# A change to a kernel

A Trainium2 kernel in raw Bass. Each change is traced through the code before it is run; then its result is given, and at the end why.

## The inputs

The reference program's inputs, by name, type and shape:

~~~text
L0_attn_X: float32 [8, 512, 128]
L0_attn_W_in: float32 [128, 4096]
L0_attn_b_in: float32 [4096]
L0_attn_W_out: float32 [1024, 128]
L0_attn_b_out: float32 [128]
L0_ffn_W1: float32 [8, 128, 512]
L0_ffn_b1: float32 [8, 512]
L0_ffn_W2: float32 [8, 512, 128]
L0_ffn_b2: float32 [8, 128]
L0_ffn_Wr: float32 [128, 8]
L0_ffn_br: float32 [8]
L1_attn_W_q: float32 [128, 128]
L1_attn_b_q: float32 [128]
L1_attn_W_k: float32 [128, 128]
L1_attn_b_k: float32 [128]
L1_attn_W_v: float32 [128, 128]
L1_attn_b_v: float32 [128]
L1_attn_W_o: float32 [128, 128]
L1_attn_b_o: float32 [128]
L1_ffn_w_router: float32 [128]
L1_ffn_w_block: float32 [128, 128]
~~~

## The kernel

This version passes the check below. Parts that the changes do not touch are left out, as marked.

~~~python
from contextlib import ExitStack
import numpy as np
import concourse.bass as bass
from concourse import mybir
ALU = mybir.AluOpType
ACT = mybir.ActivationFunctionType
AX = mybir.AxisListType
F32 = mybir.dt.float32
F32R = mybir.dt.float32r
P = 128
B, T, D = 8, 512, 128
NC = T // P
H0, E0 = 16, 64
PAIRS = H0 // 2
QUADS = H0 // 4
ATT_EPS = 1e-4
LN_EPS = 1e-5
NE, FF = 8, 512
NF = FF // P
TOP_K = 2
H1, E1 = 16, 8
LIN_EPS = 1e-6
KEEP = T * 3 // 4
N_QUAD, N_V, N_OUT = 8, 2 * NC, 2
N_BATCH = QUADS * N_QUAD + N_V + N_OUT
def build(nc, a, out):
    def scratch(name, shape):
        return nc.dram_tensor(name, shape, F32, kind="Internal").ap()
    xnT = scratch("xnT", (B, P, T))
    x1 = scratch("x1", (B, P, NC, D))
    dsum = scratch("head_sums", (QUADS, 2, 2, T))
    drec = scratch("head_recips", (QUADS, 2, 2, T))
    build_first_norm(nc, a, xnT)
    build_attention(nc, a, xnT, x1, dsum, drec)
    build_rest(nc, a, x1, out)
def build_first_norm(nc, a, xnT):
    with ExitStack() as ctx:
        def sb(name, shape):
            return ctx.enter_context(nc.sbuf_tensor(name, shape, F32))
        def sem(name):
            return ctx.enter_context(nc.semaphore(name))
        x = sb("x0", [P, B * NC, D])
        ident = sb("ident0", [P, P])
        holder = sb("holder", [P, 1])
        stats = sb("stats", [P, 2, NC, 6])
        mv = sb("mv", [P, 2, NC, 2])
        std = sb("std", [P, 2, NC])
        rstd = sb("rstd", [P, 2, NC])
        xn = sb("xn", [P, 2, NC, D])
        xT = sb("xT", [P, 2, T])
        tp = ctx.enter_context(nc.psum_tensor("tp0", [P, 2, T], F32))
        s_ident = sem("s_ident")
        s_x0 = [sem("s_x0_first"), sem("s_x0_second")]
        s_stats = sem("s_stats")
        s_mv = sem("s_mv")
        s_std = sem("s_std")
        s_rstd = sem("s_rstd")
        s_xn = sem("s_xn")
        s_tp = sem("s_tp")
        s_xT = sem("s_xT")
        s_out = [sem("s_xT_out0"), sem("s_xT_out1")]
        block = ctx.enter_context(nc.Block())
        X = a["X"].rearrange("(n p) d -> p n d", p=P)
        HALF = B * NC // 2
        @block.sync
        def _(sp):
            sp.dma_start(x[:, 0:HALF, :], X[:, 0:HALF, :]).then_inc(s_x0[0], 16)
            sp.dma_start(x[:, HALF:, :], X[:, HALF:, :]).then_inc(s_x0[1], 16)
            sp.dma_start(ident[:, :], a["c_ident"]).then_inc(s_ident, 16)
            with sp.Fori(0, B // 2) as h:
                for u in range(2):
                    sp.wait_ge(s_xT, 2 * h + u + 1)
                    sp.dma_start(xnT[bass.ds(2 * h + u, 1)].rearrange("o p t -> p (o t)"), xT[:, u, :]).then_inc(s_out[u], 16)
            for u in range(2):
                sp.wait_ge(s_out[u], 16 * B // 2)
        @block.vector
        def _(dve):
            def norm(b, u):
                if not isinstance(b, int):
                    dve.wait_ge(s_tp, b - 1)
                layernorm_stats(nc, dve, x, b, stats[:, u], mv[:, u], b, s_stats, s_mv, holder[:, :])
                layernorm_apply(nc, dve, x, b, xn[:, u], mv[:, u], std[:, u], rstd[:, u], b, s_std, s_rstd, s_xn)
            dve.wait_ge(s_x0[0], 16)
            for u in range(2):
                norm(u, u)
            dve.wait_ge(s_x0[1], 16)
            with dve.Fori(1, B // 2) as h:
                for u in range(2):
                    norm(2 * h + u, u)
        @block.scalar
        def _(act):
            def turned(b, u):
                root(nc, act, std[:, u, :], mv[:, u], b, s_mv, s_std)
                act.wait_ge(s_tp, b + 1)
                if not isinstance(b, int):
                    act.wait_ge(s_out[u], 8 * (b - u))
                nc.scalar.copy(xT[:, u, :], tp[:, u, :]).then_inc(s_xT, 1)
            for u in range(2):
                turned(u, u)
            with act.Fori(1, B // 2) as h:
                for u in range(2):
                    turned(2 * h + u, u)
        @block.tensor
        def _(pe):
            def turn(b, u):
                pe.wait_ge(s_xn, NC * (b + 1))
                if not isinstance(b, int):
                    pe.wait_ge(s_xT, b - 1)
                for c in range(NC):
                    m = nc.tensor.transpose(tp[:, u, c * P:(c + 1) * P], xn[:, u, c, :], ident[:, :])
                m.then_inc(s_tp, 1)
            pe.wait_ge(s_ident, 16)
            for u in range(2):
                turn(u, u)
            with pe.Fori(1, B // 2) as h:
                for u in range(2):
                    turn(2 * h + u, u)
def product(nc, out, lhsT, rhs, start=True, stop=True):
    for i, (u, v) in enumerate(((0, 0), (1, 0), (0, 1))):
        m = nc.tensor.matmul(out, lhsT[u], rhs[v], start=start and i == 0, stop=stop and i == 2)
    return m
def build_attention(nc, a, xnT, x1, dsum, drec):
    with ExitStack() as ctx:
        def sb(name, shape, dt=F32):
            return ctx.enter_context(nc.sbuf_tensor(name, shape, dt))
        def psum(name, shape):
            return ctx.enter_context(nc.psum_tensor(name, shape, F32))
        def sem(name):
            return ctx.enter_context(nc.semaphore(name))
        xf = sb("xf", [P, T])
        xs = [sb("xh", [P, T], F32R), sb("xl", [P, T], F32R)]
        wqkg = [sb("wqkg_h", [P, PAIRS, 3, P], F32R), sb("wqkg_l", [P, PAIRS, 3, P], F32R)]
        wv = [sb("wv_h", [P, H0 * E0], F32R), sb("wv_l", [P, H0 * E0], F32R)]
        wout = sb("wout", [P, PAIRS, D])
        bqkg = sb("bqkg", [P, PAIRS, 3])
        bv = sb("bv", [P, H0 * E0])
        bout = sb("bout", [P, 1])
        ident = sb("ident1", [P, P])
        nsel = sb("nsel", [P, 2, P])
        qk = sb("qk", [P, 2, T])
        sq = sb("sq", [P, 2, 2, T])
        zero = sb("zero", [P, 1])
        query = sb("query", [P, 4, T])
        key = sb("key", [P, 4, T])
        gT = sb("gT", [P, PAIRS, T])
        hT = sb("hT", [P, PAIRS, T])
        vt = sb("vt", [P, NC, PAIRS, 3, E0])
        w = sb("w", [P, 2, 4, NC, T])
        srow = sb("srow", [P, 2, T])
        ssum = sb("ssum", [P, 2 * 2 * T // P])
        srec = sb("srec", [P, 2 * 2 * T // P])
        oT = sb("oT", [P, T])
        xc = sb("xc", [P, NC, D])
        pj = psum("pj", [P, 2, T])
        sc = psum("sc", [P, 2, 2, T])
        av = psum("av", [P, 2, T])
        s_w_in = sem("s_w_in")
        s_in = sem("s_in")
        s_wsplit = sem("s_wsplit")
        s_ones = sem("s_ones")
        s_xf = sem("s_xf")
        s_xs = sem("s_xs")
        s_pj = sem("s_pj")
        s_pj_free = sem("s_pj_free")
# ... lines 165 to 174 left out
        s_sum_out = sem("s_sum_out")
# ... lines 176 to 180 left out
        s_hT = sem("s_hT")
        s_xc = sem("s_xc")
        s_x1_out = sem("s_x1_out")
        N_IN = 6
        def qkg_base(b, q):
            if isinstance(b, int) and b == 0 and q < 2:
                return q * N_QUAD
            after = ((N_QUAD - N_OUT) - N_QUAD, N_QUAD - N_OUT, 2 * N_QUAD + N_V - N_OUT, 3 * N_QUAD + N_V)[q]
            if isinstance(b, int) and b == 0 and q == 2:
                after += N_OUT
            return b * N_BATCH + after
        def norm_base(b, q):
            if q == 2 and not (isinstance(b, int) and b == 0):
                return qkg_base(b, q) + 6 + N_OUT
            return qkg_base(b, q) + 6
        def v_base(b):
            return norm_base(b, 1) + 2
        def out_base(b):
            if isinstance(b, int) and b == B - 1:
                return norm_base(b, 3) + 2
            return qkg_base(b + 1, 2) + 6
        def later(b, q, n):
            return b + (q + n) // QUADS, (q + n) % QUADS
        block = ctx.enter_context(nc.Block())
        @block.sync
        def _(sp):
            n = PAIRS * 3 * P
            staged = w[:, 1].rearrange("p u c t -> p (u c t)")
            sp.dma_start(staged[:, 0:n], a["W_qkg"].rearrange("p g i e -> p (g i e)")).then_inc(s_w_in, 16)
            sp.dma_start(staged[:, n:n + H0 * E0], a["W_v"]).then_inc(s_w_in, 16)
            def load_xf(b):
                sp.dma_start(xf[:, :], xnT[bass.ds(b, 1)].rearrange("o p t -> p (o t)")).then_inc(s_xf, 16)
            load_xf(0)
            sp.dma_start(bqkg[:, :, :], a["b_qkg"]).then_inc(s_in, 16)
            sp.dma_start(nsel[:, :, :], a["c_nsel"]).then_inc(s_in, 16)
            sp.dma_start(bv[:, :], a["b_v"].partition_broadcast(P)).then_inc(s_in, 16)
            sp.dma_start(wout[:, :, :], a["W_out"].rearrange("(g p) d -> p g d", p=P)).then_inc(s_in, 16)
            sp.dma_start(bout[:, :], a["b_out"].rearrange("(p o) -> p o", o=1)).then_inc(s_in, 16)
            sp.dma_start(ident[:, :], a["c_ident"]).then_inc(s_in, 16)
            def load_xc(b):
                sp.dma_start(xc[:, :, :], a["X"][bass.ds(b * T, T), :].rearrange("(c p) d -> p c d", p=P)).then_inc(s_xc, 16)
            load_xc(0)
            def normalizer(b, q):
                j = b * QUADS + q
                sp.wait_ge(s_srow, 4 * (j + 1))
                sp.dma_start(dsum[q:q + 1, :, 0, :], srow[64:65, :, :]).then_inc(s_sum_out, 16)
                sp.dma_start(dsum[q:q + 1, :, 1, :], srow[0:1, :, :]).then_inc(s_sum_out, 16)
                sp.wait_ge(s_sum_out, 32 * (j + 1))
                sp.dma_start(ssum[:, :], dsum[q].rearrange("g v t -> (g v t)").rearrange("(p k) -> p k", p=P)).then_inc(s_sum_in, 16)
                sp.wait_ge(s_rec, j + 1)
                sp.dma_start(drec[q].rearrange("g v t -> (g v t)").rearrange("(p k) -> p k", p=P), srec[:, :]).then_inc(s_rec_out, 16)
                sp.wait_ge(s_rec_out, 16 * (j + 1))
                for v in range(2):
                    sp.dma_start(hT[64 * v:64 * v + 64, 2 * q:2 * q + 2, :],
                                 drec[q, :, v, :].partition_broadcast(64)).then_inc(s_bc, 16)
            def store_x1(b):
                sp.wait_ge(s_pj_free, out_base(b) + 2)
                sp.dma_start(x1[bass.ds(b, 1)].rearrange("o p c d -> p (o c) d"), xc[:, :, :]).then_inc(s_x1_out, 16)
                sp.wait_ge(s_x1_out, 16 * (b + 1))
            with sp.Fori(0, B - 1) as b:
                sp.wait_ge(s_xs, 2 * b + 2)
                load_xf(b + 1)
                for q in range(QUADS):
                    normalizer(b, q)
                store_x1(b)
                load_xc(b + 1)
            for q in range(QUADS):
                normalizer(B - 1, q)
            store_x1(B - 1)
        @block.gpsimd
        def _(pool):
            nc.gpsimd.memset(query[:, :, :], 0.0).then_inc(s_ones, 1)
            nc.gpsimd.memset(key[:, :, :], 0.0).then_inc(s_ones, 1)
            nc.gpsimd.memset(vt[:, :, :, 1, :], 1.0).then_inc(s_ones, 1)
            pool.wait_ge(s_ones, 3)
            nc.gpsimd.memset(query[96:97, :, :], 1.0).then_inc(s_ones, 1)
            pool.wait_ge(s_ones, 4)
            nc.gpsimd.memset(key[64:65, :, :], 1.0).then_inc(s_ones, 1)
            pool.wait_ge(s_ones, 5)
            nc.gpsimd.memset(zero[:, :], 0.0).then_inc(s_ones, 1)
            pool.wait_ge(s_ones, 6)
            def split_x(b):
                pool.wait_ge(s_xf, 16 * (b + 1))
                if not isinstance(b, int):
                    pool.wait_ge(s_pj, qkg_base(b - 1, 3) + 6)
                nc.gpsimd.tensor_tensor(xs[0][:, :], xf[:, :], zero[:, 0:1].to_broadcast([P, T]), ALU.add).then_inc(s_xs, 1)
                pool.wait_ge(s_xs, 2 * b + 1)
                nc.gpsimd.tensor_tensor(xs[1][:, :], xf[:, :], xs[0][:, :].bitcast(F32), ALU.subtract).then_inc(s_xs, 1)
            def squares(b, q):
                for r in range(2):
                    for i in range(2):
                        pool.wait_ge(s_pj_free, qkg_base(b, q) + 3 * r + i + 1)
                        nc.gpsimd.tensor_tensor(sq[:, r, i, :], qk[:, i, :], qk[:, i, :], ALU.mult).then_inc(s_sq, 1)
            split_x(0)
            squares(0, 0)
            squares(0, 1)
            squares(0, 2)
            with pool.Fori(0, B - 1) as b:
                squares(b, 3)
                split_x(b + 1)
                for q in range(3):
                    squares(b + 1, q)
            squares(B - 1, 3)
        @block.tensor
        def _(pe):
            pe.wait_ge(s_wsplit, 4)
            def bank_free(n):
                if not isinstance(n, int) or n >= 2:
                    pe.wait_ge(s_pj_free, n - 1)
            def values(b):
                n = v_base(b)
                for c in range(NC):
                    for h in range(2):
                        bank_free(n + 2 * c + h)
                        product(nc, pj[:, h, :], [x[:, c * P:(c + 1) * P] for x in xs],
                                [v[:, h * T:(h + 1) * T] for v in wv]).then_inc(s_pj, 1)
            def projections(b, q, r):
                n = qkg_base(b, q)
                if q == 0:
                    pe.wait_ge(s_xs, 2 * b + 2)
                for i in range(3):
                    bank_free(n + 3 * r + i)
                    product(nc, pj[:, (3 * r + i) % 2, :], [m[:, 2 * q + r, i, :] for m in wqkg],
                            [x[:, :] for x in xs]).then_inc(s_pj, 1)
            def sums_of_squares(b, q):
                n = norm_base(b, q)
                for r in range(2):
                    g = (b * QUADS + q) * 2 + r
                    bank_free(n + r)
                    pe.wait_ge(s_sq, 2 * g + 2)
                    nc.tensor.matmul(pj[:, r, :], nsel[:, 0, :], sq[:, r, 0, :], start=True, stop=False)
                    nc.tensor.matmul(pj[:, r, :], nsel[:, 1, :], sq[:, r, 1, :],
                                     start=False, stop=True).then_inc(s_pj, 1)
# ... lines 314 to 325 left out
            def weighted_values(b, q, u):
                n = (b * QUADS + q) * 4 + u
                pe.wait_ge(s_w, n + 1)
                pe.wait_ge(s_av_free, n + 1)
                for c in range(NC):
                    lhsT = vt[:, c, 2 * q + u // 2, u % 2:u % 2 + 2, :].rearrange("p i e -> p (i e)")
                    m = nc.tensor.matmul(av[:, u % 2, :], lhsT, w[:, q % 2, u, c, :], start=(c == 0), stop=(c == NC - 1))
                m.then_inc(s_av, 1)
            def output(b):
# ... lines 335 to 347 left out
            def body(b, q, first=False, last=False):
# ... lines 349 to 361 left out
                    weighted_values(*last_quad, 2)
                if ends:
                    turn_output(b - 1)
                if not last:
                    sums_of_squares(*next_quad)
                if not first:
                    weighted_values(*last_quad, 3)
                if q == 0:
                    values(b)
            projections(0, 0, 0)
            projections(0, 0, 1)
            pe.wait_ge(s_in, 16 * N_IN)
            sums_of_squares(0, 0)
# ... lines 375 to 388 left out
        def _(dve):
            def bank_out(n):
                dve.wait_ge(s_pj, n + 1)
            def values(b):
                n = v_base(b)
                for c in range(NC):
                    for h in range(2):
                        bank_out(n + 2 * c + h)
                        nc.vector.tensor_tensor(vt[:, c, 4 * h:4 * h + 4, 0:3:2, :],
                                                pj[:, h, :].rearrange("p (g v e) -> p g v e", v=2, e=E0),
                                                bv[:, h * T:(h + 1) * T].rearrange("p (g v e) -> p g v e", v=2, e=E0),
                                                ALU.add).then_inc(s_pj_free, 1)
            def projections(b, q, r):
                n = qkg_base(b, q)
                j = b * QUADS + q
# ... lines 404 to 421 left out
            def sums_of_squares(b, q):
                n = norm_base(b, q)
                for r in range(2):
                    u = 2 * r
                    bank_out(n + r)
                    for v in range(2):
                        nc.vector.tensor_copy(query[64:65, u + v, :], pj[32 * v:32 * v + 1, r, :])
                    nc.vector.tensor_copy(key[96:97, u, :], pj[64:65, r, :])
                    nc.vector.tensor_copy(key[96:97, u + 1, :], pj[96:97, r, :]).then_inc(s_pj_free, 1)
# ... lines 431 to 436 left out
            def weighted_values(b, q, u):
                j = b * QUADS + q
                n = j * 4 + u
                lo, row = (0, 64) if u % 2 == 0 else (64, 0)
                g = 2 * q + u // 2
                dve.wait_ge(s_av, n + 1)
                if u == 0 and (not isinstance(j, int) or j >= 1):
                    dve.wait_ge(s_sum_out, 32 * j)
                nc.vector.tensor_copy(srow[row:row + 1, u // 2, :], av[row:row + 1, u % 2, :]).then_inc(s_srow, 1)
                dve.wait_ge(s_pj_free, qkg_base(b, q) + 3 * (u // 2) + 3)
                nc.vector.tensor_tensor(gT[lo:lo + 64, g, :], av[lo:lo + 64, u % 2, :], gT[lo:lo + 64, g, :],
                                        ALU.mult).then_inc(s_av_free, 1)
# ... lines 449 to 460 left out
            def output(b):
                n = out_base(b)
                bank_out(n)
                nc.vector.tensor_scalar(oT[:, :], pj[:, 0, :], bout[:, 0:1], None, ALU.add).then_inc(s_pj_free, 1)
            def add_output(b):
                n = out_base(b)
                bank_out(n + 1)
                dve.wait_ge(s_xc, 16 * (b + 1))
                nc.vector.tensor_tensor(xc[:, :, :], xc[:, :, :], pj[:, 1, :].rearrange("p (c d) -> p c d", c=NC),
                                        ALU.add).then_inc(s_pj_free, 1)
            def body(b, q, done=2, last=False):
                distances(b, q, 0)
                if done >= 2:
                    reciprocals(*later(b, q, -2))
                for u in range(1, 4):
                    distances(b, q, u)
# ... lines 477 to 483 left out
                    normalize(*later(b, q, -2))
                if done >= 1:
                    weighted_values(*last_quad, 1)
                if not last:
                    projections(*next_quad, 1)
                if ends:
                    output(b - 1)
                if done >= 1:
                    weighted_values(*last_quad, 2)
                if ends:
                    add_output(b - 1)
                if not last:
                    sums_of_squares(*next_quad)
                if done >= 1:
                    weighted_values(*last_quad, 3)
                if q == 0:
                    values(b)
            dve.wait_ge(s_w_in, 32)
            n = 0
            for k, (hi, lo) in enumerate((wqkg, wv)):
                size = (PAIRS * 3 * P, H0 * E0)[k]
# ... lines 505 to 513 left out
                nc.vector.memset(av[:, u, :], 0.0).then_inc(s_av_free, 1)
            dve.wait_ge(s_in, 16 * N_IN)
            dve.wait_ge(s_ones, 5)
            projections(0, 0, 0)
            projections(0, 0, 1)
            sums_of_squares(0, 0)
            body(0, 0, done=0)
# ... lines 521 to 535 left out
            add_output(B - 1)
        @block.scalar
        def _(act):
            def weights(j, slot):
                for u in range(4):
                    act.wait_ge(s_d2, 2 * (j * 4 + u + 1))
                    nc.scalar.activation(w[:, slot, u, :, :], w[:, slot, u, :, :], ACT.Sqrt).then_inc(s_sqrt, 1)
                def ln(u):
                    act.wait_ge(s_sqrt, j * 4 + u + 1)
                    nc.scalar.activation(w[:, slot, u, :, :], w[:, slot, u, :, :], ACT.Ln, bias=ATT_EPS).then_inc(s_ln, 1)
                nc.scalar.preload_act_table_set("natural_log_exp_and_others")
                ln(0)
                for u in range(4):
                    if u < 3:
                        ln(u + 1)
                    act.wait_ge(s_ln, j * 4 + u + 1)
                    nc.scalar.activation(w[:, slot, u, :, :], w[:, slot, u, :, :], ACT.Exp, scale=-2.0).then_inc(s_w, 1)
            with act.Fori(0, B * QUADS // 2) as h:
                for slot in range(2):
                    weights(2 * h + slot, slot)
def layernorm_stats(nc, dve, x, b, stats, mv, n, s_stats, s_mv, holder):
    nc.vector.memset(holder, 0.0)
    for c in range(NC):
        nc.vector.bn_stats(stats[:, c, :], chunk(x, b, c)).then_inc(s_stats, 1)
    dve.wait_ge(s_stats, NC * (n + 1))
    nc.vector.memset(holder, 0.0)
    for c in range(NC):
        nc.vector.bn_aggr(mv[:, c, :], stats[:, c, :]).then_inc(s_mv, 1)
def layernorm_apply(nc, dve, x, b, xn, mv, std, rstd, n, s_std, s_rstd, s_xn):
    dve.wait_ge(s_std, n + 1)
    nc.vector.reciprocal(rstd, std).then_inc(s_rstd, 1)
    dve.wait_ge(s_rstd, n + 1)
    for c in range(NC):
        nc.vector.tensor_scalar(xn[:, c, :], chunk(x, b, c), mv[:, c, 0:1], rstd[:, c:c + 1],
                                ALU.subtract, ALU.mult).then_inc(s_xn, 1)
def root(nc, act, std, mv, n, s_mv, s_std):
    act.wait_ge(s_mv, NC * (n + 1))
    nc.scalar.activation(std, mv[:, :, 1], ACT.Sqrt, bias=LN_EPS).then_inc(s_std, 1)
def chunk(x, b, c):
    return x[:, bass.ds(b * NC + c, 1), :].rearrange("p o d -> p (o d)")
def build_rest(nc, a, x1, out):
    with ExitStack() as ctx:
        def sb(name, shape, dt=F32):
            return ctx.enter_context(nc.sbuf_tensor(name, shape, dt))
        def psum(name, shape):
            return ctx.enter_context(nc.psum_tensor(name, shape, F32))
        x = sb("x", [P, B * NC, D])
        ident = sb("ident", [P, P])
        w1 = sb("w1", [P, NE, FF])
        w1s = [sb("w1_h", [P, NE, FF], F32R), sb("w1_l", [P, NE, FF], F32R)]
        w2 = sb("w2", [P, NE * NF, D])
# ... lines 587 to 602 left out
        holder = sb("holder2", [P, 1])
# ... lines 604 to 619 left out
        xs = [sb("xs_h", [P, T], F32R), sb("xs_l", [P, T], F32R)]
# ... lines 621 to 645 left out
        rb = psum("rb", [P, 2, T])
        ta = psum("ta", [P, T])
        tb = psum("tb", [P, 2, T])
        names = """in_x in_front in_w1 in_w2 in_tail ones2 w1s chain_f chain_t
                 stats_f mv_f std_f rstd_f xn_f turn_f xT_f logits exp rw_next rwT_ps rwT xs rb z hr hm y yT yT_ps
                 stats_t mv_t std_t rstd_t xn_t turn_t xT_t qT_ps qT kv_ps kv kvm_ps kvm nd_ps o1 o1T_ps o1T y1_ps
                 score_col score_ps blk gel res out_dma""".split()
        S = {n: ctx.enter_context(nc.semaphore("s_" + n)) for n in names}
        NU = NE * NF
        front_loads = [
            (ident[:, :], a["c_ident"]), (wr[:, :], a["Wr"]), (br[:, :], a["br"].partition_broadcast(P)),
            (etri[:, :, :], a["c_etri"]), (b1[:, :], a["b1"]), (b2[:, :], a["b2"]),
# ... lines 658 to 665 left out
        N_F = 13
        N_T = 13
# ... lines 668 to 674 left out
        block = ctx.enter_context(nc.Block())
        @block.sync
        def _(sp):
            sp.dma_start(x[:, 0:NC, :], x1[0]).then_inc(S["in_x"], 16)
            for dst, src in front_loads:
                sp.dma_start(dst, src).then_inc(S["in_front"], 16)
            for e in range(NE):
                sp.dma_start(w1[:, e, :], a["W1"][e]).then_inc(S["in_w1"], 16)
                sp.wait_ge(S["in_w1"], 16 * (e + 1))
                if e == 0:
                    sp.dma_start(w2[:, :, :], a["W2"].rearrange("e (k p) d -> p (e k) d", p=P)).then_inc(S["in_w2"], 16)
            sp.dma_start(x[:, NC:, :].rearrange("p (b c) d -> p b c d", c=NC),
                         x1[1:].rearrange("b p c d -> p b c d")).then_inc(S["in_x"], 16)
            for dst, src in tail_loads:
                sp.dma_start(dst, src).then_inc(S["in_tail"], 16)
            with sp.Fori(0, B) as b:
                sp.wait_ge(S["res"], b + 1)
                sp.dma_start(out[bass.ds(b, 1)].rearrange("o (c p) d -> p (o c) d", p=P), res[:, :, :]).then_inc(S["out_dma"], 16)
            sp.wait_ge(S["out_dma"], 16 * B + 1)
        @block.gpsimd
        def _(pool):
            nc.gpsimd.memset(kv[:, :, 2 * D:2 * D + 1], 1.0).then_inc(S["ones2"], 1)
            nc.gpsimd.memset(res[:, :, :], 0.0).then_inc(S["out_dma"], 1)
        @block.scalar
        def _(act):
            def root_f(f):
                root(nc, act, std_f[:, :], mv_f, f, S["mv_f"], S["std_f"])
# ... lines 702 to 780 left out
        def _(pe):
# ... lines 782 to 863 left out
            def batch(b, tail=True, front=True):
# ... lines 865 to 873 left out
                for k in range(NU):
# ... lines 875 to 910 left out
                    if k % NF == 0 and k // NF + 1 < NE:
                        spread(b, k // NF + 1)
                    pe.wait_ge(S["hm"], b * NU + k + 1)
                    if isinstance(b, int) and b == 0 and k == 0:
                        pe.wait_ge(S["in_w2"], 16)
                    m = nc.tensor.matmul(y[:, :], w2[:, k, :], hm[:, k % 2, :], start=False, stop=(k == NU - 1))
                    if k + 2 < NU:
                        hidden(b, k + 2)
# ... lines 919 to 940 left out
        def _(dve):
            V = nc.vector
# ... lines 943 to 951 left out
            def lf(f, ins):
                link("chain_f", N_F, f, ins)
# ... lines 954 to 981 left out
                V.tensor_copy(xs[0][:, :], xT_f[:, :]).then_inc(S["xs"], 1)
                dve.wait_ge(S["rw_next"], f + 1)
                V.tensor_copy(rw[:, :, :], rw_next[:, :, :]).then_inc(S["xs"], 1)
                dve.wait_ge(S["xs"], 3 * f + 2)
                V.tensor_tensor(xs[1][:, :], xT_f[:, :], xs[0][:, :].bitcast(F32), ALU.subtract).then_inc(S["xs"], 1)
# ... lines 987 to 1044 left out
                    ins = V.scalar_tensor_tensor(res[:, c, :], gel[:, c, :], keep[:, 0, c:c + 1], res[:, c, :], ALU.mult, ALU.add)
                ins.then_inc(S["res"], 1)
            def split_w1(e):
                dve.wait_ge(S["in_w1"], 16 * (e + 1))
                V.tensor_copy(w1s[0][:, e, :], w1[:, e, :]).then_inc(S["w1s"], 1)
                dve.wait_ge(S["w1s"], 2 * e + 1)
                V.tensor_tensor(w1s[1][:, e, :], w1[:, e, :], w1s[0][:, e, :].bitcast(F32), ALU.subtract).then_inc(S["w1s"], 1)
            def batch(b, tail=True, front=True):
                t, f = b - 1, b + 1
                for k in range(NU):
# ... lines 1055 to 1101 left out
                    if isinstance(b, int) and b == 0 and k % NF == 1 and k // NF + 2 < NE:
                        split_w1(k // NF + 2)
                    if isinstance(b, int) and b == 0 and k == 2:
                        dve.wait_ge(S["in_x"], 32)
                    n = b * NU + k
                    if k % NF == 0:
                        dve.wait_ge(S["rb"], b * NE + k // NF + 1)
# ... lines 1109 to 1159 left out
def kernel(**inputs):
# ... lines 1161 to 1183 left out
    a = {k: nc.dram_tensor(f"in_{k}", v.shape, F32, kind="ExternalInput").ap() for k, v in arrays.items()}
    out = nc.dram_tensor("out", (B, T, D), F32, kind="ExternalOutput").ap()
# ... lines 1186 to 1189 left out
~~~

## The check

Each version is built for the chip and then run in the instruction-level simulator with its race detector on. The run must end, and the outputs must be finite and agree with the reference within bounds. A version can fail by a data race, a semaphore race, a deadlock, NaN or inf, wrong values, a read of memory that it has not written, or a refusal by the build. The simulator fills memory that was never written with NaN and refuses most reads of bytes that still belong to an earlier tile.

## Change 1, to the kernel above

~~~diff
--- before.py
+++ after.py
@@ -21,105 +21,21 @@
 H1, E1 = 16, 8
 LIN_EPS = 1e-6
 KEEP = T * 3 // 4
-N_QUAD, N_V, N_OUT = 8, 2 * NC, 2
-N_BATCH = QUADS * N_QUAD + N_V + N_OUT
+N_QKG, N_SUM, N_V, N_OUT, N_TURN = 6, 2, 2 * NC, 2, 2
+N_BATCH = QUADS * (N_QKG + N_SUM) + N_V + N_OUT + N_TURN
 def build(nc, a, out):
     def scratch(name, shape):
         return nc.dram_tensor(name, shape, F32, kind="Internal").ap()
-    xnT = scratch("xnT", (B, P, T))
     x1 = scratch("x1", (B, P, NC, D))
     dsum = scratch("head_sums", (QUADS, 2, 2, T))
     drec = scratch("head_recips", (QUADS, 2, 2, T))
-    build_first_norm(nc, a, xnT)
-    build_attention(nc, a, xnT, x1, dsum, drec)
+    build_attention(nc, a, x1, dsum, drec)
     build_rest(nc, a, x1, out)
-def build_first_norm(nc, a, xnT):
-    with ExitStack() as ctx:
-        def sb(name, shape):
-            return ctx.enter_context(nc.sbuf_tensor(name, shape, F32))
-        def sem(name):
-            return ctx.enter_context(nc.semaphore(name))
-        x = sb("x0", [P, B * NC, D])
-        ident = sb("ident0", [P, P])
-        holder = sb("holder", [P, 1])
-        stats = sb("stats", [P, 2, NC, 6])
-        mv = sb("mv", [P, 2, NC, 2])
-        std = sb("std", [P, 2, NC])
-        rstd = sb("rstd", [P, 2, NC])
-        xn = sb("xn", [P, 2, NC, D])
-        xT = sb("xT", [P, 2, T])
-        tp = ctx.enter_context(nc.psum_tensor("tp0", [P, 2, T], F32))
-        s_ident = sem("s_ident")
-        s_x0 = [sem("s_x0_first"), sem("s_x0_second")]
-        s_stats = sem("s_stats")
-        s_mv = sem("s_mv")
-        s_std = sem("s_std")
-        s_rstd = sem("s_rstd")
-        s_xn = sem("s_xn")
-        s_tp = sem("s_tp")
-        s_xT = sem("s_xT")
-        s_out = [sem("s_xT_out0"), sem("s_xT_out1")]
-        block = ctx.enter_context(nc.Block())
-        X = a["X"].rearrange("(n p) d -> p n d", p=P)
-        HALF = B * NC // 2
-        @block.sync
-        def _(sp):
-            sp.dma_start(x[:, 0:HALF, :], X[:, 0:HALF, :]).then_inc(s_x0[0], 16)
-            sp.dma_start(x[:, HALF:, :], X[:, HALF:, :]).then_inc(s_x0[1], 16)
-            sp.dma_start(ident[:, :], a["c_ident"]).then_inc(s_ident, 16)
-            with sp.Fori(0, B // 2) as h:
-                for u in range(2):
-                    sp.wait_ge(s_xT, 2 * h + u + 1)
-                    sp.dma_start(xnT[bass.ds(2 * h + u, 1)].rearrange("o p t -> p (o t)"), xT[:, u, :]).then_inc(s_out[u], 16)
-            for u in range(2):
-                sp.wait_ge(s_out[u], 16 * B // 2)
-        @block.vector
-        def _(dve):
-            def norm(b, u):
-                if not isinstance(b, int):
-                    dve.wait_ge(s_tp, b - 1)
-                layernorm_stats(nc, dve, x, b, stats[:, u], mv[:, u], b, s_stats, s_mv, holder[:, :])
-                layernorm_apply(nc, dve, x, b, xn[:, u], mv[:, u], std[:, u], rstd[:, u], b, s_std, s_rstd, s_xn)
-            dve.wait_ge(s_x0[0], 16)
-            for u in range(2):
-                norm(u, u)
-            dve.wait_ge(s_x0[1], 16)
-            with dve.Fori(1, B // 2) as h:
-                for u in range(2):
-                    norm(2 * h + u, u)
-        @block.scalar
-        def _(act):
-            def turned(b, u):
-                root(nc, act, std[:, u, :], mv[:, u], b, s_mv, s_std)
-                act.wait_ge(s_tp, b + 1)
-                if not isinstance(b, int):
-                    act.wait_ge(s_out[u], 8 * (b - u))
-                nc.scalar.copy(xT[:, u, :], tp[:, u, :]).then_inc(s_xT, 1)
-            for u in range(2):
-                turned(u, u)
-            with act.Fori(1, B // 2) as h:
-                for u in range(2):
-                    turned(2 * h + u, u)
-        @block.tensor
-        def _(pe):
-            def turn(b, u):
-                pe.wait_ge(s_xn, NC * (b + 1))
-                if not isinstance(b, int):
-                    pe.wait_ge(s_xT, b - 1)
-                for c in range(NC):
-                    m = nc.tensor.transpose(tp[:, u, c * P:(c + 1) * P], xn[:, u, c, :], ident[:, :])
-                m.then_inc(s_tp, 1)
-            pe.wait_ge(s_ident, 16)
-            for u in range(2):
-                turn(u, u)
-            with pe.Fori(1, B // 2) as h:
-                for u in range(2):
-                    turn(2 * h + u, u)
 def product(nc, out, lhsT, rhs, start=True, stop=True):
     for i, (u, v) in enumerate(((0, 0), (1, 0), (0, 1))):
         m = nc.tensor.matmul(out, lhsT[u], rhs[v], start=start and i == 0, stop=stop and i == 2)
     return m
-def build_attention(nc, a, xnT, x1, dsum, drec):
+def build_attention(nc, a, x1, dsum, drec):
     with ExitStack() as ctx:
         def sb(name, shape, dt=F32):
             return ctx.enter_context(nc.sbuf_tensor(name, shape, dt))
@@ -127,7 +43,13 @@
             return ctx.enter_context(nc.psum_tensor(name, shape, F32))
         def sem(name):
             return ctx.enter_context(nc.semaphore(name))
-        xf = sb("xf", [P, T])
+        xa = sb("xa", [P, NC, D])
+        stats = sb("stats", [P, NC, 6])
+        mv = sb("mv", [P, NC, 2])
+        std = sb("std", [P, NC])
+        rstd = sb("rstd", [P, NC])
+        holder = sb("holder", [P, 1])
+        xn = sb("xn", [P, NC, D])
         xs = [sb("xh", [P, T], F32R), sb("xl", [P, T], F32R)]
         wqkg = [sb("wqkg_h", [P, PAIRS, 3, P], F32R), sb("wqkg_l", [P, PAIRS, 3, P], F32R)]
         wv = [sb("wv_h", [P, H0 * E0], F32R), sb("wv_l", [P, H0 * E0], F32R)]
@@ -139,12 +61,11 @@
         nsel = sb("nsel", [P, 2, P])
         qk = sb("qk", [P, 2, T])
         sq = sb("sq", [P, 2, 2, T])
-        zero = sb("zero", [P, 1])
         query = sb("query", [P, 4, T])
         key = sb("key", [P, 4, T])
         gT = sb("gT", [P, PAIRS, T])
         hT = sb("hT", [P, PAIRS, T])
-        vt = sb("vt", [P, NC, PAIRS, 3, E0])
+        vt = sb("vt", [P, NC, PAIRS, 2 * E0 + 32])
         w = sb("w", [P, 2, 4, NC, T])
         srow = sb("srow", [P, 2, T])
         ssum = sb("ssum", [P, 2 * 2 * T // P])
@@ -156,9 +77,15 @@
         av = psum("av", [P, 2, T])
         s_w_in = sem("s_w_in")
         s_in = sem("s_in")
+        s_ident = sem("s_ident")
         s_wsplit = sem("s_wsplit")
         s_ones = sem("s_ones")
-        s_xf = sem("s_xf")
+        s_xa = sem("s_xa")
+        s_stats = sem("s_stats")
+        s_mv = sem("s_mv")
+        s_std = sem("s_std")
+        s_rstd = sem("s_rstd")
+        s_xn = sem("s_xn")
         s_xs = sem("s_xs")
         s_pj = sem("s_pj")
         s_pj_free = sem("s_pj_free")
@@ -181,50 +108,54 @@
         s_hT = sem("s_hT")
         s_xc = sem("s_xc")
         s_x1_out = sem("s_x1_out")
-        N_IN = 6
+        N_IN = 5
         def qkg_base(b, q):
-            if isinstance(b, int) and b == 0 and q < 2:
-                return q * N_QUAD
-            after = ((N_QUAD - N_OUT) - N_QUAD, N_QUAD - N_OUT, 2 * N_QUAD + N_V - N_OUT, 3 * N_QUAD + N_V)[q]
-            if isinstance(b, int) and b == 0 and q == 2:
-                after += N_OUT
-            return b * N_BATCH + after
+            n = (0, N_QKG + N_SUM, 2 * (N_QKG + N_SUM) + N_V, 3 * (N_QKG + N_SUM) + N_V + N_OUT)[q]
+            if isinstance(b, int) and b == 0 and q < 3:
+                n += N_TURN
+            return b * N_BATCH + n
         def norm_base(b, q):
+            between = 0
             if q == 2 and not (isinstance(b, int) and b == 0):
-                return qkg_base(b, q) + 6 + N_OUT
-            return qkg_base(b, q) + 6
+                between = N_OUT
+            if q == 3 and not (isinstance(b, int) and b == B - 1):
+                between = N_TURN
+            return qkg_base(b, q) + N_QKG + between
         def v_base(b):
-            return norm_base(b, 1) + 2
+            return norm_base(b, 1) + N_SUM
         def out_base(b):
             if isinstance(b, int) and b == B - 1:
-                return norm_base(b, 3) + 2
-            return qkg_base(b + 1, 2) + 6
+                return norm_base(b, 3) + N_SUM
+            return qkg_base(b + 1, 2) + N_QKG
+        def turn_base(b):
+            if isinstance(b, int) and b == 0:
+                return 0
+            return qkg_base(b - 1, 3) + N_QKG
         def later(b, q, n):
             return b + (q + n) // QUADS, (q + n) % QUADS
         block = ctx.enter_context(nc.Block())
         @block.sync
         def _(sp):
+            X = a["X"].rearrange("(b c p) d -> b p c d", c=NC, p=P)
+            def load_x(tile, b, sem):
+                sp.dma_start(tile[:, :, :], X[bass.ds(b, 1)].rearrange("o p c d -> p (o c) d")).then_inc(sem, 16)
+            load_x(xa, 0, s_xa)
+            sp.dma_start(ident[:, :], a["c_ident"]).then_inc(s_ident, 16)
             n = PAIRS * 3 * P
             staged = w[:, 1].rearrange("p u c t -> p (u c t)")
             sp.dma_start(staged[:, 0:n], a["W_qkg"].rearrange("p g i e -> p (g i e)")).then_inc(s_w_in, 16)
             sp.dma_start(staged[:, n:n + H0 * E0], a["W_v"]).then_inc(s_w_in, 16)
-            def load_xf(b):
-                sp.dma_start(xf[:, :], xnT[bass.ds(b, 1)].rearrange("o p t -> p (o t)")).then_inc(s_xf, 16)
-            load_xf(0)
             sp.dma_start(bqkg[:, :, :], a["b_qkg"]).then_inc(s_in, 16)
             sp.dma_start(nsel[:, :, :], a["c_nsel"]).then_inc(s_in, 16)
             sp.dma_start(bv[:, :], a["b_v"].partition_broadcast(P)).then_inc(s_in, 16)
             sp.dma_start(wout[:, :, :], a["W_out"].rearrange("(g p) d -> p g d", p=P)).then_inc(s_in, 16)
             sp.dma_start(bout[:, :], a["b_out"].rearrange("(p o) -> p o", o=1)).then_inc(s_in, 16)
-            sp.dma_start(ident[:, :], a["c_ident"]).then_inc(s_in, 16)
-            def load_xc(b):
-                sp.dma_start(xc[:, :, :], a["X"][bass.ds(b * T, T), :].rearrange("(c p) d -> p c d", p=P)).then_inc(s_xc, 16)
-            load_xc(0)
+            load_x(xc, 0, s_xc)
             def normalizer(b, q):
                 j = b * QUADS + q
                 sp.wait_ge(s_srow, 4 * (j + 1))
                 sp.dma_start(dsum[q:q + 1, :, 0, :], srow[64:65, :, :]).then_inc(s_sum_out, 16)
-                sp.dma_start(dsum[q:q + 1, :, 1, :], srow[0:1, :, :]).then_inc(s_sum_out, 16)
+                sp.dma_start(dsum[q:q + 1, :, 1, :], srow[32:33, :, :]).then_inc(s_sum_out, 16)
                 sp.wait_ge(s_sum_out, 32 * (j + 1))
                 sp.dma_start(ssum[:, :], dsum[q].rearrange("g v t -> (g v t)").rearrange("(p k) -> p k", p=P)).then_inc(s_sum_in, 16)
                 sp.wait_ge(s_rec, j + 1)
@@ -238,12 +169,12 @@
                 sp.dma_start(x1[bass.ds(b, 1)].rearrange("o p c d -> p (o c) d"), xc[:, :, :]).then_inc(s_x1_out, 16)
                 sp.wait_ge(s_x1_out, 16 * (b + 1))
             with sp.Fori(0, B - 1) as b:
-                sp.wait_ge(s_xs, 2 * b + 2)
-                load_xf(b + 1)
+                sp.wait_ge(s_xn, NC * (b + 1))
+                load_x(xa, b + 1, s_xa)
                 for q in range(QUADS):
                     normalizer(b, q)
                 store_x1(b)
-                load_xc(b + 1)
+                load_x(xc, b + 1, s_xc)
             for q in range(QUADS):
                 normalizer(B - 1, q)
             store_x1(B - 1)
@@ -251,42 +182,38 @@
         def _(pool):
             nc.gpsimd.memset(query[:, :, :], 0.0).then_inc(s_ones, 1)
             nc.gpsimd.memset(key[:, :, :], 0.0).then_inc(s_ones, 1)
-            nc.gpsimd.memset(vt[:, :, :, 1, :], 1.0).then_inc(s_ones, 1)
+            nc.gpsimd.memset(vt[:, :, :, E0:E0 + 32], 1.0).then_inc(s_ones, 1)
             pool.wait_ge(s_ones, 3)
             nc.gpsimd.memset(query[96:97, :, :], 1.0).then_inc(s_ones, 1)
             pool.wait_ge(s_ones, 4)
             nc.gpsimd.memset(key[64:65, :, :], 1.0).then_inc(s_ones, 1)
             pool.wait_ge(s_ones, 5)
-            nc.gpsimd.memset(zero[:, :], 0.0).then_inc(s_ones, 1)
-            pool.wait_ge(s_ones, 6)
-            def split_x(b):
-                pool.wait_ge(s_xf, 16 * (b + 1))
-                if not isinstance(b, int):
-                    pool.wait_ge(s_pj, qkg_base(b - 1, 3) + 6)
-                nc.gpsimd.tensor_tensor(xs[0][:, :], xf[:, :], zero[:, 0:1].to_broadcast([P, T]), ALU.add).then_inc(s_xs, 1)
-                pool.wait_ge(s_xs, 2 * b + 1)
-                nc.gpsimd.tensor_tensor(xs[1][:, :], xf[:, :], xs[0][:, :].bitcast(F32), ALU.subtract).then_inc(s_xs, 1)
             def squares(b, q):
                 for r in range(2):
                     for i in range(2):
                         pool.wait_ge(s_pj_free, qkg_base(b, q) + 3 * r + i + 1)
                         nc.gpsimd.tensor_tensor(sq[:, r, i, :], qk[:, i, :], qk[:, i, :], ALU.mult).then_inc(s_sq, 1)
-            split_x(0)
             squares(0, 0)
             squares(0, 1)
             squares(0, 2)
             with pool.Fori(0, B - 1) as b:
                 squares(b, 3)
-                split_x(b + 1)
                 for q in range(3):
                     squares(b + 1, q)
             squares(B - 1, 3)
         @block.tensor
         def _(pe):
-            pe.wait_ge(s_wsplit, 4)
             def bank_free(n):
                 if not isinstance(n, int) or n >= 2:
                     pe.wait_ge(s_pj_free, n - 1)
+            def turn(b):
+                n = turn_base(b)
+                pe.wait_ge(s_xn, NC * (b + 1))
+                for h in range(2):
+                    bank_free(n + h)
+                    for c in range(2 * h, 2 * h + 2):
+                        m = nc.tensor.transpose(pj[:, h, c % 2 * P:(c % 2 + 1) * P], xn[:, c, :], ident[:, :])
+                    m.then_inc(s_pj, 1)
             def values(b):
                 n = v_base(b)
                 for c in range(NC):
@@ -297,7 +224,7 @@
             def projections(b, q, r):
                 n = qkg_base(b, q)
                 if q == 0:
-                    pe.wait_ge(s_xs, 2 * b + 2)
+                    pe.wait_ge(s_pj_free, turn_base(b) + 2)
                 for i in range(3):
                     bank_free(n + 3 * r + i)
                     product(nc, pj[:, (3 * r + i) % 2, :], [m[:, 2 * q + r, i, :] for m in wqkg],
@@ -328,7 +255,7 @@
                 pe.wait_ge(s_w, n + 1)
                 pe.wait_ge(s_av_free, n + 1)
                 for c in range(NC):
-                    lhsT = vt[:, c, 2 * q + u // 2, u % 2:u % 2 + 2, :].rearrange("p i e -> p (i e)")
+                    lhsT = vt[:, c, 2 * q + u // 2, 32 * (u % 2):32 * (u % 2) + P]
                     m = nc.tensor.matmul(av[:, u % 2, :], lhsT, w[:, q % 2, u, c, :], start=(c == 0), stop=(c == NC - 1))
                 m.then_inc(s_av, 1)
             def output(b):
@@ -362,12 +289,17 @@
                     weighted_values(*last_quad, 2)
                 if ends:
                     turn_output(b - 1)
+                if q == 2 and not (isinstance(b, int) and b == B - 1):
+                    turn(b + 1)
                 if not last:
                     sums_of_squares(*next_quad)
                 if not first:
                     weighted_values(*last_quad, 3)
                 if q == 0:
                     values(b)
+            pe.wait_ge(s_ident, 16)
+            turn(0)
+            pe.wait_ge(s_wsplit, 4)
             projections(0, 0, 0)
             projections(0, 0, 1)
             pe.wait_ge(s_in, 16 * N_IN)
@@ -389,15 +321,33 @@
         def _(dve):
             def bank_out(n):
                 dve.wait_ge(s_pj, n + 1)
+            def norm_stats(b):
+                dve.wait_ge(s_xa, 16 * (b + 1))
+                layernorm_stats(nc, dve, xa, 0, stats, mv, b, s_stats, s_mv, holder[:, :])
+            def norm_apply(b):
+                layernorm_apply(nc, dve, xa, 0, xn, mv, std[:, :], rstd[:, :], b, s_std, s_rstd, s_xn)
+            def turned(b):
+                n = turn_base(b)
+                for h in range(2):
+                    bank_out(n + h)
+                    half = slice(h * T // 2, (h + 1) * T // 2)
+                    nc.vector.tensor_copy(xs[0][:, half], pj[:, h, 0:T // 2]).then_inc(s_xs, 1)
+                    dve.wait_ge(s_xs, 2 * b + h + 1)
+                    nc.vector.tensor_tensor(xs[1][:, half], pj[:, h, 0:T // 2], xs[0][:, half].bitcast(F32),
+                                            ALU.subtract).then_inc(s_pj_free, 1)
             def values(b):
                 n = v_base(b)
                 for c in range(NC):
                     for h in range(2):
                         bank_out(n + 2 * c + h)
-                        nc.vector.tensor_tensor(vt[:, c, 4 * h:4 * h + 4, 0:3:2, :],
-                                                pj[:, h, :].rearrange("p (g v e) -> p g v e", v=2, e=E0),
-                                                bv[:, h * T:(h + 1) * T].rearrange("p (g v e) -> p g v e", v=2, e=E0),
-                                                ALU.add).then_inc(s_pj_free, 1)
+                        heads = "p (g v e) -> p g v e"
+                        vpair = vt[:, c, 4 * h:4 * h + 4, :]
+                        for v in range(2):
+                            m = nc.vector.tensor_tensor(vpair[:, :, v * (E0 + 32):v * (E0 + 32) + E0],
+                                                        pj[:, h, :].rearrange(heads, v=2, e=E0)[:, :, v, :],
+                                                        bv[:, h * T:(h + 1) * T].rearrange(heads, v=2, e=E0)[:, :, v, :],
+                                                        ALU.add)
+                        m.then_inc(s_pj_free, 1)
             def projections(b, q, r):
                 n = qkg_base(b, q)
                 j = b * QUADS + q
@@ -437,7 +387,7 @@
             def weighted_values(b, q, u):
                 j = b * QUADS + q
                 n = j * 4 + u
-                lo, row = (0, 64) if u % 2 == 0 else (64, 0)
+                lo, row = (0, 64) if u % 2 == 0 else (64, 32)
                 g = 2 * q + u // 2
                 dve.wait_ge(s_av, n + 1)
                 if u == 0 and (not isinstance(j, int) or j >= 1):
@@ -469,7 +419,10 @@
                 nc.vector.tensor_tensor(xc[:, :, :], xc[:, :, :], pj[:, 1, :].rearrange("p (c d) -> p c d", c=NC),
                                         ALU.add).then_inc(s_pj_free, 1)
             def body(b, q, done=2, last=False):
+                normed = q == 2 and not (isinstance(b, int) and b == B - 1)
                 distances(b, q, 0)
+                if normed:
+                    norm_stats(b + 1)
                 if done >= 2:
                     reciprocals(*later(b, q, -2))
                 for u in range(1, 4):
@@ -484,6 +437,8 @@
                     normalize(*later(b, q, -2))
                 if done >= 1:
                     weighted_values(*last_quad, 1)
+                if normed:
+                    norm_apply(b + 1)
                 if not last:
                     projections(*next_quad, 1)
                 if ends:
@@ -492,12 +447,16 @@
                     weighted_values(*last_quad, 2)
                 if ends:
                     add_output(b - 1)
+                if normed:
+                    turned(b + 1)
                 if not last:
                     sums_of_squares(*next_quad)
                 if done >= 1:
                     weighted_values(*last_quad, 3)
                 if q == 0:
                     values(b)
+            norm_stats(0)
+            norm_apply(0)
             dve.wait_ge(s_w_in, 32)
             n = 0
             for k, (hi, lo) in enumerate((wqkg, wv)):
@@ -514,6 +473,7 @@
                 nc.vector.memset(av[:, u, :], 0.0).then_inc(s_av_free, 1)
             dve.wait_ge(s_in, 16 * N_IN)
             dve.wait_ge(s_ones, 5)
+            turned(0)
             projections(0, 0, 0)
             projections(0, 0, 1)
             sums_of_squares(0, 0)
@@ -536,13 +496,16 @@
             add_output(B - 1)
         @block.scalar
         def _(act):
-            def weights(j, slot):
+            def weights(b, q):
+                j, slot = b * QUADS + q, q % 2
                 for u in range(4):
                     act.wait_ge(s_d2, 2 * (j * 4 + u + 1))
                     nc.scalar.activation(w[:, slot, u, :, :], w[:, slot, u, :, :], ACT.Sqrt).then_inc(s_sqrt, 1)
                 def ln(u):
                     act.wait_ge(s_sqrt, j * 4 + u + 1)
                     nc.scalar.activation(w[:, slot, u, :, :], w[:, slot, u, :, :], ACT.Ln, bias=ATT_EPS).then_inc(s_ln, 1)
+                if q == 2 and not (isinstance(b, int) and b == B - 1):
+                    root(nc, act, std[:, :], mv, b + 1, s_mv, s_std)
                 nc.scalar.preload_act_table_set("natural_log_exp_and_others")
                 ln(0)
                 for u in range(4):
@@ -550,9 +513,12 @@
                         ln(u + 1)
                     act.wait_ge(s_ln, j * 4 + u + 1)
                     nc.scalar.activation(w[:, slot, u, :, :], w[:, slot, u, :, :], ACT.Exp, scale=-2.0).then_inc(s_w, 1)
-            with act.Fori(0, B * QUADS // 2) as h:
-                for slot in range(2):
-                    weights(2 * h + slot, slot)
+            root(nc, act, std[:, :], mv, 0, s_mv, s_std)
+            with act.Fori(0, B - 1) as b:
+                for q in range(QUADS):
+                    weights(b, q)
+            for q in range(QUADS):
+                weights(B - 1, q)
 def layernorm_stats(nc, dve, x, b, stats, mv, n, s_stats, s_mv, holder):
     nc.vector.memset(holder, 0.0)
     for c in range(NC):
@@ -646,11 +612,13 @@
         rb = psum("rb", [P, 2, T])
         ta = psum("ta", [P, T])
         tb = psum("tb", [P, 2, T])
-        names = """in_x in_front in_w1 in_w2 in_tail ones2 w1s chain_f chain_t
+        names = """in_x in_front in_tail ones2 w1s chain_f chain_t
                  stats_f mv_f std_f rstd_f xn_f turn_f xT_f logits exp rw_next rwT_ps rwT xs rb z hr hm y yT yT_ps
                  stats_t mv_t std_t rstd_t xn_t turn_t xT_t qT_ps qT kv_ps kv kvm_ps kvm nd_ps o1 o1T_ps o1T y1_ps
                  score_col score_ps blk gel res out_dma""".split()
         S = {n: ctx.enter_context(nc.semaphore("s_" + n)) for n in names}
+        in_w1 = [ctx.enter_context(nc.semaphore(f"s_in_w1_{e}")) for e in range(NE)]
+        in_w2 = [ctx.enter_context(nc.semaphore(f"s_in_w2_{e}")) for e in range(NE)]
         NU = NE * NF
         front_loads = [
             (ident[:, :], a["c_ident"]), (wr[:, :], a["Wr"]), (br[:, :], a["br"].partition_broadcast(P)),
@@ -679,10 +647,8 @@
             for dst, src in front_loads:
                 sp.dma_start(dst, src).then_inc(S["in_front"], 16)
             for e in range(NE):
-                sp.dma_start(w1[:, e, :], a["W1"][e]).then_inc(S["in_w1"], 16)
-                sp.wait_ge(S["in_w1"], 16 * (e + 1))
-                if e == 0:
-                    sp.dma_start(w2[:, :, :], a["W2"].rearrange("e (k p) d -> p (e k) d", p=P)).then_inc(S["in_w2"], 16)
+                sp.dma_start(w1[:, e, :], a["W1"][e]).then_inc(in_w1[e], 16)
+                sp.dma_start(w2[:, e * NF:(e + 1) * NF, :], a["W2"][e].rearrange("(k p) d -> p k d", p=P)).then_inc(in_w2[e], 16)
             sp.dma_start(x[:, NC:, :].rearrange("p (b c) d -> p b c d", c=NC),
                          x1[1:].rearrange("b p c d -> p b c d")).then_inc(S["in_x"], 16)
             for dst, src in tail_loads:
@@ -911,8 +877,8 @@
                     if k % NF == 0 and k // NF + 1 < NE:
                         spread(b, k // NF + 1)
                     pe.wait_ge(S["hm"], b * NU + k + 1)
-                    if isinstance(b, int) and b == 0 and k == 0:
-                        pe.wait_ge(S["in_w2"], 16)
+                    if isinstance(b, int) and b == 0 and k % NF == 0:
+                        pe.wait_ge(in_w2[k // NF], 16)
                     m = nc.tensor.matmul(y[:, :], w2[:, k, :], hm[:, k % 2, :], start=False, stop=(k == NU - 1))
                     if k + 2 < NU:
                         hidden(b, k + 2)
@@ -1045,7 +1011,7 @@
                     ins = V.scalar_tensor_tensor(res[:, c, :], gel[:, c, :], keep[:, 0, c:c + 1], res[:, c, :], ALU.mult, ALU.add)
                 ins.then_inc(S["res"], 1)
             def split_w1(e):
-                dve.wait_ge(S["in_w1"], 16 * (e + 1))
+                dve.wait_ge(in_w1[e], 16)
                 V.tensor_copy(w1s[0][:, e, :], w1[:, e, :]).then_inc(S["w1s"], 1)
                 dve.wait_ge(S["w1s"], 2 * e + 1)
                 V.tensor_tensor(w1s[1][:, e, :], w1[:, e, :], w1s[0][:, e, :].bitcast(F32), ALU.subtract).then_inc(S["w1s"], 1)
~~~

### Trace

1. The diff, in order.
- Constants: N_QKG=6, N_SUM=2, N_V=8, N_OUT=2, N_TURN=2, so N_BATCH=44. The xnT scratch and `build_first_norm` go.
- New SBUF xa, stats, mv, std, rstd, holder, xn. Out go xf and zero. vt rows become 160 wide.
- New semaphores for ident, xa and the norm. `N_IN` is 5.
- New `qkg_base`, `norm_base`, `turn_base`.
- SP: loads of xa and xc, and the sum row is now `srow[32:33]`.
- Pool: a narrower ones block, no `split_x`.
- PE: `turn`, a wait on s_pj_free, a new lhsT window.
- DVE: `norm_stats`, `norm_apply`, `turned`, split `values`, row 32.
- ACT: `weights(b, q)` with `root`.
- Rest: per-expert semaphores in_w1[e] and in_w2[e]; SP's waits between the W1 loads go.

2. Space. xa, xn and the small tiles add 4260 bytes. xf and zero give back 2052, and vt shrinks from 24576 to 20480. The net change is minus 1888 bytes. PSUM keeps pj, sc, av at two, four and two banks. In the rest, the printed names count 51, plus 16 for experts, within the 256 semaphores on the core, of which some are reserved.

3. Do the bank numbers match the order of use? Batch 0: turn(0) uses 0-1, q0 2-7 and sums 8-9, q1 10-15 and sums 16-17, values 18-25, q2 26-31 and sums 32-33, q3 34-39, turn(1) 40-41, sums 42-43. The formulas give 2, 10, 26 (24+2), 34 and `turn_base(1)`=34+6=40. Batch 1 starts at 44: q1 52, sums 58, values 60-67, q2 68, output 74-75, sums 76-77, q3 78, turn(2) 84, sums 86, next 88. At b=7, q3 starts at 308+34=342, sums at 348 without a turn, output at 350. All bases are even, so bank parity holds. Pool's printed loop uses symbolic b only for (b,3) and b+1, which need no batch-0 correction.

4. A symbolic b=0 with q=1 would give 8 where the true base is 10. Could `weighted_values` wait too low on gT? The old formula had the same gap of two (6 against 8). The loop heads are left out. On its own merits, DVE also waits s_av there, and PE reached that product only after `bank_free` waits on far later s_pj_free values. The gT writes are therefore ordered.

5. The vt window. Columns 0-63 hold v0, 64-95 ones, 96-159 v1. For u even, 0:128 gives v0 on rows 0-63 and ones on 64-95. For u odd, 32:160 gives v0's tail on rows 0-31, ones on 32-63, v1 on 64-127. DVE reads row 32 and values from `lo`=64, and SP stores `srow[32:33]`. All four agree. Pool fills exactly 64:96; `values` writes 0:64 and 96:160. Every lhsT column has been written. Each addition has one PSUM input, and the increment sits on the second of two ordered DVE instructions.

6. Is xs overwritten early? `turned(b+1)` waits s_pj for the transpose. On PE that transpose follows values(b) and the projections of (b,3), the last readers; the Trainium skill's tensor-engine page states that matmuls complete in program order. For q=0, PE waits `turn_base(b) + 2`, which the second subtraction reaches after both halves of xh and xl. The s_xs waits are 2b+1 and 2b+2, reached by one copy each, so the same-engine read of xh is covered. Columns h*256 to h*256+255 match chunks 2h and 2h+1.

7. xa, xn, mv and std. SP reloads xa after s_xn ≥ 4(b+1), so every reader of batch b has finished. xn(b+1) follows DVE's s_pj wait for turn(b). mv(b+1) follows the s_std(b) wait, so ACT has read the old one. `bn_aggr` waits for all four `bn_stats`, and rstd is waited for. mv reaches `norm_apply` through s_std. One xa load is in flight at a time, and the same holds for xc, reloaded only after the store wait.

8. Deadlock? At the start DVE norms batch 0, with ACT's root first on its queue. PE turns, then waits for the weight split, which DVE does next; then `turned(0)` raises s_pj_free to 2. In body(b,2), DVE issues all distances before `norm_apply`. ACT needs those four distances and s_mv, already given, to produce std. PE's turn(b+1) waits s_xn, which DVE gives before `projections(..., 1)`. SP loads xa(b+1) before normalizer(b,0), needing only s_xn(b) and store_x1(b-1), whose addition is in body(b,1). No cycle shows. At B-1 the guards on PE, DVE and ACT drop the turn together, given that the left-out tail passes the int B-1.

9. Counts. Five s_in loads match N_IN=5, and ident has its own wait on PE. Pool's s_ones ends at 5, which DVE waits for; zero had no reader besides `split_x`. The printed X rearrangement gives x[p,c,d] = X[b*512+c*128+p], and (o c) merges since 4*128 rows make a batch.

10. W1 and W2. Each in_w1[e] and in_w2[e] has one DMA and a wait of 16. PE waits at k=0,4,...,28, and w2 columns 4e to 4e+3 match. No partial increment of another load can meet those waits.

11. What else leaned on the removed SP waits? S["in_x"] serves two loads: x1[0], and x1[1:] after the experts. A printed wait asks for 32; the batch-0 wait, presumably 16, is in left-out lines. Formerly eight W1 waits stood between the two issues; now nothing does. The Trainium skill's DMA page warns that two DMAs in flight on one semaphore can fill a count early. Were the old waits an ordering? They named in_w1, not in_x, so they never formally proved that x1[0] had landed, but in practice they spaced the loads widely. The new spacing is the data volume queued between them. This remains a possible semaphore race, not a certain one.

12. Weighing. Numbering, the vt window, the norm chain and the expert semaphores all close. The riskiest new access is the overwrite of xs by `turned`, closed by `bank_out(n + h)` behind PE's in-order transposes. The remaining doubt is in_x, where a detector that counts loads in flight would report a semaphore race. The more likely forecast is a pass.

Verdict before the run: it passes the check (chance of passing: 66 in 100).

### Result

The version failed with a semaphore race.

~~~text
SemaphoreRace: SP (I-2862) increments semaphore 133:s_in_x from 16 to 32 and is not ordered after DVE (I-4375)'s wait for it >= 16, which can be met by SP (I-2839) (incremented it to 16) and also by this update: on hardware the wait may pass after either.
~~~

## Trying a fix

Step 11 found this fault: SP I-2839 and I-2862 are the two `S["in_x"]` loads, and DVE I-4375's wait for 16 admits either. The removed `S["in_w1"]` waits had supplied the order. SP must wait for 16 before the second load; later counts stay 32.

~~~diff
--- before.py
+++ after.py
@@ -650,4 +650,5 @@
                 sp.dma_start(w1[:, e, :], a["W1"][e]).then_inc(in_w1[e], 16)
                 sp.dma_start(w2[:, e * NF:(e + 1) * NF, :], a["W2"][e].rearrange("(k p) d -> p k d", p=P)).then_inc(in_w2[e], 16)
+            sp.wait_ge(S["in_x"], 16)
             sp.dma_start(x[:, NC:, :].rearrange("p (b c) d -> p b c d", c=NC),
                          x1[1:].rearrange("b p c d -> p b c d")).then_inc(S["in_x"], 16)
~~~

With the wait, the update from 16 to 32 is ordered after the increment that DVE's wait counts, so only the load of `x1[0]` can meet it. SP waits for its own earlier load, which depends on no engine, so no deadlock arises. The expert semaphores carry one load each, and all counts stay. The remaining risk is a second fault that this message hid, such as wrong values; the printed numbering gives no sign of one. Chance of passing: 88 in 100.

The patched version passed the check.

The run confirms that ordering the second load behind SP's wait for `x1[0]` ends the race, and shows no further fault; the patched version was not run on a chip. The patch cures the fault. DVE's wait for 16 stands in left-out lines, and its value is taken from the message. The patch gives up the freedom to issue `x1[1:]` and the `tail_loads` before `x1[0]` has landed. All expert loads still precede that wait, and the split semaphores of the change stay.

## Why change 1 failed

An increment that a wait did not count is safe if ordered after that wait or after the increments it counted. The DMA page of the Trainium skill says that each engine's increment lands after that engine's earlier writes, across queues. Both `x1[0]` and a W1 tile span 128 partitions, so 16 engines: the first W1 wait proved `x1[0]` complete. With those waits gone, an engine that has finished `x1[1:]` can add to the count while another still writes `x1[0]`, so a chip could read `x1[0]` partly landed, probably rarely.

The trace in hindsight. Step 11 found the right pair but left it as a doubt. It said that the old waits "never formally proved that x1[0] had landed". That was assumed; the strongly ordered increment, with 16 engines for each load, does prove it. Having taken them for mere spacing, the step compared them with "the data volume queued between them", which orders nothing, and called the race possible where it was certain to be reported. The printed `dve.wait_ge(S["in_x"], 32)` beside two increments of 16 points to a semaphore used in two stages, and the deleted waits were the only SP waits between the issues. Step 12 then gave this doubt too little weight and forecast a pass.

Step 10 cleared the new per-expert semaphores correctly, but looked only at them and not at the other semaphore whose issues the deleted waits had separated. The sums in steps 2 and 3 recount correctly: minus 1888 bytes, 51 names, and bases 44, 342 and 350.

To carry over. When a wait between DMA issues is removed, list every semaphore incremented on both sides of it. Where one is waited for at an intermediate value, something that remains, or a new wait as in the patch, must order the later increment after that wait or after the increments that it counts, unless the loads are given separate semaphores.
